# A change to a kernel

A Trainium2 kernel in raw Bass. Each change is traced through the code before it is run; then its result is given, and at the end why.

## The inputs

The reference program's inputs, by name, type and shape:

~~~text
L0_attn_x: float32 [1, 2048, 128]
L0_attn_Wqkv: float32 [128, 384]
L0_attn_bqkv: float32 [384]
L0_attn_Wout: float32 [128, 128]
L0_attn_bout: float32 [128]
L0_ffn_W_up: float32 [64, 1024]
L0_ffn_A_up: float32 [64, 64, 32]
L0_ffn_B_up: float32 [64, 64, 32]
L0_ffn_scale_up: float32 [1]
L0_ffn_bias_up: float32 [4096]
L0_ffn_W_down: float32 [64, 4096]
L0_ffn_A_down: float32 [64, 32, 64]
L0_ffn_B_down: float32 [64, 32, 64]
L0_ffn_scale_down: float32 [1]
L0_ffn_bias_down: float32 [1024]
L1_attn_W_in: float32 [512, 128]
L1_attn_conv_w: float32 [256, 1, 4]
L1_attn_conv_b: float32 [256]
L1_attn_W_B: float32 [64, 256]
L1_attn_W_C: float32 [256, 64]
L1_attn_D_param: float32 [256]
L1_attn_W_out: float32 [128, 256]
L1_attn_ln_gamma: float32 [128]
L1_attn_ln_beta: float32 [128]
L1_ffn_phi_w: float32 [2048, 128]
L1_ffn_phi_b: float32 [2048]
L1_ffn_expert_w: float32 [64, 128, 128]
L1_ffn_expert_b: float32 [64, 128]
~~~

## The kernel

This version passes the check below. Parts that the changes do not touch are left out, as marked.

~~~python
from contextlib import ExitStack
import numpy as np
import concourse.bass as bass
from concourse import mybir
F32 = mybir.dt.float32
BF16 = mybir.dt.bfloat16
I32 = mybir.dt.int32
U32 = mybir.dt.uint32
ALU = mybir.AluOpType
ACT = mybir.ActivationFunctionType
AX_X = mybir.AxisListType.X
P = 128
# ... lines 13 to 32 left out
            self.cleared.append(self.nc.alloc_semaphore(name=f"{self.tag}_{name}"))
            return self.cleared[-1]
        return self.ctx.enter_context(self.nc.semaphore(f"{self.tag}_{name}"))
class Norm:
    def __init__(self, nc, a, name, nt, in_psum=False):
        self.nc, self.nt = nc, nt
        self.dve_tiles = range(0, nt // 2) if in_psum else range(0, nt, 2)
        self.act_tiles = range(nt // 2, nt) if in_psum else range(1, nt, 2)
        self.stats = a.sb(f"{name}_stats", [P, nt, 6])
        self.tmp = a.sb(f"{name}_tmp", [P, 8, nt])
        self.chain = Count(a.sem(f"{name}_chain"))
        self.var_ready = a.sem(f"{name}_var")
        self.std_ready = a.sem(f"{name}_std")
        self.factors = a.sem(f"{name}_factors")
        self.by_dve = a.sem(f"{name}_by_dve")
        self.by_act = a.sem(f"{name}_by_act")
    def tile_stats(self, t, src):
        self.chain.up(self.nc.vector.bn_stats(self.stats[:, t, :], src))
    def variance(self, dve, t0=0, t1=None):
        t1 = self.nt if t1 is None else t1
        v, tmp, st = self.nc.vector, self.tmp, self.stats
        col = lambda k: tmp[:, k, t0:t1]
        self.chain.settle(dve)
        me, mo, se, so = (st[:, t0:t1, k] for k in (1, 4, 2, 5))
        v.tensor_tensor(col(0), me, mo, ALU.add)
        v.tensor_tensor(col(1), me, mo, ALU.subtract)
        self.chain.up(v.tensor_tensor(col(3), se, so, ALU.add))
        self.chain.settle(dve)
        v.tensor_scalar(col(2), col(0), 0.5, None, ALU.mult)
        self.chain.up(v.scalar_tensor_tensor(out=col(4), in0=col(1), scalar=0.25, in1=col(1), op0=ALU.mult, op1=ALU.mult))
        self.chain.up(v.tensor_scalar(col(3), col(3), 1.0 / P, EPS, ALU.mult, ALU.add))
        self.chain.settle(dve)
        v.tensor_tensor(col(5), col(3), col(4), ALU.add).then_inc(self.var_ready, 1)
    def invert(self, dve, t0=0, t1=None, mark=0):
        t1 = self.nt if t1 is None else t1
        v = self.nc.vector
        col = lambda k: self.tmp[:, k, t0:t1]
        dve.wait_ge(self.std_ready, mark + 1)
        self.chain.up(v.reciprocal(col(6), col(7)))
        self.chain.settle(dve)
        v.scalar_tensor_tensor(out=col(1), in0=col(2), scalar=-1.0, in1=col(6), op0=ALU.mult, op1=ALU.mult).then_inc(self.factors, 1)
    def finish(self, dve, t0=0, t1=None, mark=0):
        self.variance(dve, t0, t1)
        self.invert(dve, t0, t1, mark)
    def root(self, act, t0=0, t1=None, mark=0):
        t1 = self.nt if t1 is None else t1
        act.wait_ge(self.var_ready, mark + 1)
        self.nc.scalar.activation(self.tmp[:, 7, t0:t1], self.tmp[:, 5, t0:t1], ACT.Sqrt).then_inc(self.std_ready, 1)
    def scale(self, t, dst, src):
        return self.nc.vector.tensor_scalar(dst, src, self.tmp[:, 2, t:t + 1], self.tmp[:, 6, t:t + 1],
                                            ALU.subtract, ALU.mult)
def scale_on_dve(ln, dst, src):
    for t in ln.dve_tiles:
        ln.scale(t, dst(t), src(t)).then_inc(ln.by_dve, 1)
def scale_on_act(act, ln, dst, src):
    act.wait_ge(ln.factors, 1)
    for t in ln.act_tiles:
        ln.nc.scalar.activation(dst(t), src(t), ACT.Identity, bias=ln.tmp[:, 1, t:t + 1], scale=ln.tmp[:, 6, t:t + 1]).then_inc(ln.by_act, 1)
def tiles_scaled(eng, ln, n):
    eng.wait_ge(ln.by_dve, n // 2)
    eng.wait_ge(ln.by_act, n // 2)
def add_dve_tiles(dve, ln, x, y, done=None):
    for n, t in enumerate(ln.dve_tiles):
        dve.wait_ge(ln.by_dve, n + 1)
        ins = ln.nc.vector.tensor_tensor(x[:, t, :], x[:, t, :], y(t), ALU.add)
        if done is not None:
            ins.then_inc(done, 1)
def add_act_tiles(pool, ln, x, y, done=None):
    for n, t in enumerate(ln.act_tiles):
        pool.wait_ge(ln.by_act, n + 1)
        ins = ln.nc.gpsimd.tensor_tensor(x[:, t, :], x[:, t, :], y(t), ALU.add)
        if done is not None:
            ins.then_inc(done, 1)
def attention(nc, x, c, d):
    H, DH, T = 16, 8, 2048
    NT = T // P
    NG, GH, NP = 4, 4, 8
    NW = NT + 1
    NU = 8
    FLAG, PARTS = 48, 49
# ... lines 113 to 119 stand in the diff
    with ExitStack() as ctx:
        used = []
        a = Alloc(nc, ctx, "at", used)
        psum = a.ps("psum", [P, 8, 512])
        SN, ST, PV, MISC = 0, 3, 6, 7
        qs = a.sb("q_stack", [P, NP, NW * P], BF16)
        ks = a.sb("k_stack", [P, NP, (NT + 2) * P], BF16)
        v9 = a.sb("v_and_one", [P, NT + 2, H, DH + 1])
        a_t = a.sb("attn_t", [P, NW * P])
        wqkv = a.sb("wqkv", [P, 3 * P])
        bqk = a.sb("bqk", [P, 2])
        bv = a.sb("bv", [P, 1])
        wout = a.sb("wout", [P, P])
        bout = a.sb("bout", [1, P])
        bias = a.sb("bias_row", [1, P])
        bias_parts = a.sb("bias_parts", [1, 3, P], BF16)
        bias_rows = a.sb("bias_rows", [3, P], BF16)
        xn = a.sb("xn", [P, NT, P])
        y = xn
        xt = a.sb("xt", [P, T])
        rest = a.sb("rest", [P, 2, 2, 512])
        part = {k: a.sb(f"part_{k}", [P, 2, T], BF16) for k in "hml"}
        ones = a.sb("ones", [3, (NT + 2) * P], BF16)
        flags = a.sb("flags", [1, (NT + 2) * P], BF16)
        mask = a.sb("mask", [P, 2 * P], BF16)
        spare = a.sb("spare", [P, 1])
        masked = a.sb("masked", [P, len(ON_DVE), 2, 2 * P], BF16)
        nm = a.sb("neg_max", [P, 2, 2, 3, NP])
        m_t = a.sb("neg_max_t", [3 * H, 2, P], BF16)
        e = a.sb("exp", [P, NG, GH, 2, P])
        rec = a.sb("rec", [P, H])
        attn = a.sb("attn", [P, H, DH])
        o_sb = a.sb("values_t", [P, NG, P])
        ln, ln_y = Norm(nc, a, "ln_x", NT), Norm(nc, a, "ln_y", NT)
        x_loaded = [a.sem(f"x_loaded_{k}") for k in range(len(GROUPS))]
        ident_loaded, qk_loaded, out_loaded = a.sem("ident_loaded"), a.sem("qk_loaded"), a.sem("out_loaded")
        pads, ones_filled, flags_filled, rows_in, v9_filled = (a.sem(k) for k in ("pads", "ones_filled", "flags_filled", "rows_in", "v9_filled"))
        consts, pv_zeroed = a.sem("consts"), a.sem("pv_zeroed")
        tp_done, xt_ready, q_done, k_done, v_done, hi_ready, rest_ready, mid_ready, low_ready, v_ready = (a.sem(k) for k in (
            "tp_psum", "xt_ready", "q_psum", "k_psum", "v_psum", "hi_ready", "rest_ready", "mid_ready", "low_ready", "v_ready"))
        stacked = [a.sem(f"stacked_{k}") for k in range(len(STACKS))]
        bias_done, bias_ready, bias_in = a.sem("bias_psum"), a.sem("bias_ready"), a.sem("bias_in")
        sn_done, sn_free, nch, mt_done, mt_ready = (a.sem(k) for k in ("sn_psum", "sn_free", "neg_max_chain", "mt_psum", "mt_ready"))
        proj_done = a.sem("proj_psum")
        nm_in = [a.sem(f"nm_in_{k}") for k in range(2)]
        st_done, exp_done, sel_done, pv_done, o_ready, on_done, rec_ready, norm_done, at_done, at_ready, y_ready = (a.sem(k) for k in (
            "st_psum", "exp_done", "sel_done", "pv_psum", "values_sbuf", "values_psum", "rec_ready", "norm_done", "at_psum", "at_ready", "y_ready"))
        misc_bf = psum[0:3 * H, MISC, 0:64].bitcast(BF16)
        head = lambda m, i: (m % 2, 2 * (m // 2) + i)
        other = lambda m: m ^ 1
        def nat_unit(w, m):
            return NU * w + m
        with nc.Block() as block:
            @block.sync
            def _(sp):
                rows = d["x"].rearrange("(t p) c -> p t c", p=P)
                sp.dma_start(x[:, 0:4, :], rows[:, 0:4, :]).then_inc(x_loaded[0], 16)
                sp.dma_start(c["ident"][:, :], d["ident"]).then_inc(ident_loaded, 16)
                sp.dma_start(wqkv[:, :], d["wqkv"]).then_inc(qk_loaded, 16)
                sp.dma_start(bqk[:, :], d["bqk"]).then_inc(qk_loaded, 16)
                for k in (1, 2):
                    t0, t1 = GROUPS[k]
                    sp.dma_start(x[:, t0:t1, :], rows[:, t0:t1, :]).then_inc(x_loaded[k], 16)
                sp.dma_start(bv[:, :], d["bv"]).then_inc(out_loaded, 16)
                sp.dma_start(wout[:, :], d["wout"]).then_inc(out_loaded, 16)
                sp.dma_start(bout[:, :], d["bout"].rearrange("(a n) -> a n", a=1)).then_inc(out_loaded, 16)
                sp.wait_ge(ones_filled, 1)
                sp.wait_ge(pads, 1)
                sp.wait_ge(flags_filled, 1)
                for half in range(2):
                    p0 = 64 * half
                    sp.dma_start(ks[p0 + FLAG:p0 + FLAG + 1, :, :], flags[:, :].unsqueeze(1).broadcast_to([1, NP, (NT + 2) * P])).then_inc(rows_in, 16)
                    sp.dma_start(ks[p0 + PARTS:p0 + PARTS + 3, :, :], ones[:, :].unsqueeze(1).broadcast_to([3, NP, (NT + 2) * P])).then_inc(rows_in, 16)
                    sp.dma_start(qs[p0 + FLAG:p0 + FLAG + 1, :, :], ones[0:1, 0:NW * P].unsqueeze(1).broadcast_to([1, NP, NW * P])).then_inc(rows_in, 16)
                def stack(group, kind):
                    r0, r1 = STACKS[group]
                    sp.wait_ge({"h": hi_ready, "m": mid_ready, "l": low_ready}[kind], 2 * r1 // 512)
                    for which, (dst, terms, pad) in enumerate(((qs, TERMS_Q, 64), (ks, TERMS_K, P))):
                        for n, k in enumerate(terms):
                            if k == kind:
# ... lines 200 to 209 stand in the diff
            def _(g):
                nc.gpsimd.memset(flags[:, P:(NT + 1) * P], 0.0)
                nc.gpsimd.memset(flags[:, 0:P], NEG)
                nc.gpsimd.memset(flags[:, (NT + 1) * P:], NEG).then_inc(flags_filled, 1)
                nc.gpsimd.memset(qs[:, :, 0:64], 0.0)
                nc.gpsimd.memset(qs[:, :, NT * P + 64:], 0.0)
                nc.gpsimd.memset(ks[:, :, 0:P], 0.0)
                nc.gpsimd.memset(ks[:, :, (NT + 1) * P:], 0.0).then_inc(pads, 1)
                ch = Count(consts)
                nc.gpsimd.memset(c["identb"][:, :], 0.0)
                ch.up(nc.gpsimd.memset(mask[:, :], 0.0))
                ch.settle(g)
                ch.up(nc.gpsimd.affine_select(out=c["identb"][:, :], in_=c["identb"][:, :], compare_op=ALU.not_equal,
                                              fill=1.0, base=0, pattern=[[-1, P]], channel_multiplier=1))
                ch.up(nc.gpsimd.affine_select(out=mask[:, :], in_=mask[:, :], compare_op=ALU.is_ge, fill=NEG, base=0, pattern=[[1, 2 * P]], channel_multiplier=-1))
                ch.settle(g)
                ch.up(nc.gpsimd.affine_select(out=mask[:, :], in_=mask[:, :], compare_op=ALU.is_ge, fill=NEG, base=P, pattern=[[-1, 2 * P]], channel_multiplier=1))
                def parts(w):
                    g.wait_ge(sn_free, NU * w + NU)
                    t = nm[:, w % 2]
                    high = lambda k: t[:, :, k, :].bitcast(BF16).rearrange("p r (h b) -> p r h b", b=2)[:, :, :, 1]
                    nc.gpsimd.tensor_tensor(t[:, :, 1, :], t[:, :, 0, :], high(0), ALU.subtract).then_inc(nch, 1)
                    g.wait_ge(nch, 2 * w + 1)
                    nc.gpsimd.tensor_tensor(t[:, :, 2, :], t[:, :, 1, :], high(1), ALU.subtract).then_inc(nch, 1)
                parts(0)
                parts(1)
                for w in range(NW):
                    for gr in range(NG):
                        g.wait_ge(exp_done, NU * w + 2 * gr + 2)
                        nc.gpsimd.affine_select(out=e[:, gr, :, 0, :], in_=e[:, gr, :, 0, :], compare_op=ALU.is_ge,
                                                fill=0.0, base=0, pattern=[[0, GH], [-1, P]], channel_multiplier=1)
                        nc.gpsimd.affine_select(out=e[:, gr, :, 1, :], in_=e[:, gr, :, 1, :], compare_op=ALU.is_ge,
                                                fill=0.0, base=0, pattern=[[0, GH], [1, P]], channel_multiplier=-1).then_inc(sel_done, 1)
                    if w + 2 < NW:
                        parts(w + 2)
                for t in range(0, 12):
                    if t < 6:
                        g.wait_ge(ln_y.by_dve, t + 1)
                    else:
                        g.wait_ge(ln_y.by_act, t - 5)
                    nc.gpsimd.tensor_tensor(x[:, t, :], x[:, t, :], y[:, t, :], ALU.add)
            @block.vector
            def _(dve):
                v = nc.vector
                v.memset(v9[:, :, :, :], 1.0).then_inc(v9_filled, 1)
                v.memset(ones[:, :], 1.0).then_inc(ones_filled, 1)
                def scale_x(t0, t1):
                    for t in range(t0, t1, 2):
                        ln.scale(t, xn[:, t, :], x[:, t, :]).then_inc(ln.by_dve, 1)
                def stats(k):
                    dve.wait_ge(x_loaded[k], 16)
                    for t in range(*GROUPS[k]):
                        ln.tile_stats(t, x[:, t, :])
                    ln.variance(dve, *GROUPS[k])
                def split(ch):
                    r0, r1 = CHUNKS[ch]
                    n = r1 - r0
                    for w in range(2):
                        src = psum[:, (2, 4)[w] + ch % 2, 0:n]
                        dve.wait_ge(hi_ready, 2 * ch + w + 1)
                        if ch >= 2:
                            dve.wait_ge(low_ready, 2 * ch + w - 3)
                        v.scalar_tensor_tensor(out=rest[:, ch % 2, w, 0:n], in0=src, scalar=bqk[:, w:w + 1], in1=part["h"][:, w, r0:r1],
                                               op0=ALU.add, op1=ALU.subtract).then_inc(rest_ready, 1)
                    for w in range(2):
                        dve.wait_ge(mid_ready, 2 * ch + w + 1)
                        v.tensor_tensor(part["l"][:, w, r0:r1], rest[:, ch % 2, w, 0:n], part["m"][:, w, r0:r1], ALU.subtract).then_inc(low_ready, 1)
                def maxima(w, m):
                    n = nat_unit(w, m)
                    if m == 0 and w >= 2:
                        dve.wait_ge(mt_done, w - 1)
                    dve.wait_ge(sn_done, n + 1)
                    r, j = head(other(m), 0)
                    if m in ON_DVE:
                        if w >= 1:
                            dve.wait_ge(sn_free, NU * (w - 1) + m + 1)
                        for i in range(2):
                            last = v.tensor_tensor_reduce(out=masked[:, ON_DVE.index(m), i, :], in0=psum[:, SN + n % 3, 256 * i:256 * i + 256], in1=mask[:, :], scale=-1.0, scalar=3.0e38,
                                                          op0=ALU.add, op1=ALU.min, accum_out=nm[:, w % 2, r, 0, j + i:j + i + 1])
                        last.then_inc(sn_free, 1)
# ... lines 290 to 314 left out
                for ch in range(1, NCH):
# ... lines 316 to 325 left out
                dve.wait_ge(v_ready, NCH)
                v.memset(psum[:, PV, :], 0.0).then_inc(pv_zeroed, 1)
                dve.wait_ge(consts, 4)
# ... lines 329 to 331 left out
                for s in range(NW):
                    for m in range(NU):
                        if s + 2 < NW:
# ... lines 335 to 339 left out
                    if s == NW - 2:
# ... lines 341 to 345 left out
                norm(NW - 1)
# ... lines 347 to 356 left out
            @block.scalar
            def _(act):
                def scale_x(k):
                    act.wait_ge(ln.factors, k + 1)
                    for t in range(GROUPS[k][0] + 1, GROUPS[k][1], 2):
                        nc.scalar.activation(xn[:, t, :], x[:, t, :], ACT.Identity, bias=ln.tmp[:, 1, t:t + 1], scale=ln.tmp[:, 6, t:t + 1]).then_inc(ln.by_act, 1)
                def take_x(ch):
                    r0, r1 = CHUNKS[ch]
                    act.wait_ge(tp_done, ch + 1)
                    nc.scalar.copy(xt[:, r0:r1], psum[:, ch % 2, 0:r1 - r0]).then_inc(xt_ready, 1)
                def high(ch):
                    r0, r1 = CHUNKS[ch]
                    for w in range(2):
                        act.wait_ge((q_done, k_done)[w], ch + 1)
                        nc.scalar.activation(part["h"][:, w, r0:r1], psum[:, (2, 4)[w] + ch % 2, 0:r1 - r0], ACT.Identity, bias=bqk[:, w:w + 1], scale=1.0).then_inc(hi_ready, 1)
                def middle(ch):
                    r0, r1 = CHUNKS[ch]
                    for w in range(2):
                        act.wait_ge(rest_ready, 2 * ch + w + 1)
                        nc.scalar.copy(part["m"][:, w, r0:r1], rest[:, ch % 2, w, 0:r1 - r0]).then_inc(mid_ready, 1)
                def take_v(ch):
                    r0, r1 = CHUNKS[ch]
                    act.wait_ge(v_done, ch + 1)
                    if ch == 0:
                        act.wait_ge(v9_filled, 1)
                    nc.scalar.copy(v9[:, 1 + r0 // P:1 + r1 // P, :, 0:DH], psum[:, 6 + ch % 2, 0:r1 - r0].rearrange("p (t h e) -> p t h e", h=H, e=DH)).then_inc(v_ready, 1)
                ln.root(act, *GROUPS[0], 0)
                scale_x(0)
                take_x(0)
                ln.root(act, *GROUPS[1], 1)
                act.wait_ge(qk_loaded, 32)
                high(0)
                scale_x(1)
                middle(0)
                take_x(1)
                ln.root(act, *GROUPS[2], 2)
                take_v(0)
                high(1)
                scale_x(2)
                middle(1)
                for ch in range(2, NCH):
                    take_x(ch)
                    take_v(ch - 1)
                    high(ch)
                    middle(ch)
                take_v(NCH - 1)
                def exps(w, m):
                    n = NU * w + m
                    act.wait_ge(st_done, n + 1)
                    if w >= 1:
                        act.wait_ge(pv_done, NG * (w - 1) + m // 2 + 1)
                    nc.scalar.activation(e[:, m // 2, 2 * (m % 2):2 * (m % 2) + 2, :, :].rearrange("p h j q -> p (h j q)"), psum[:, ST + n % 3, :], ACT.Exp, scale=scale).then_inc(exp_done, 1)
                def take_maxima(w):
                    act.wait_ge(mt_done, w + 1)
                    if w >= 2:
                        act.wait_ge(nm_in[w % 2], 32 * (w // 2))
                    nc.scalar.copy(m_t[:, w % 2, :], misc_bf).then_inc(mt_ready, 1)
                    act.wait_ge(mt_ready, w + 1)
                    for half in range(2):
                        p0 = 64 * half + PARTS
                        act.dma_start(qs[p0:p0 + 3, :, w * P:w * P + P], m_t[24 * half:24 * half + 24, w % 2, :]).then_inc(nm_in[w % 2], 16)
                def take_values(w):
                    act.wait_ge(pv_done, NG * w + NG)
                    if w >= 1:
                        act.wait_ge(on_done, w)
                    nc.scalar.copy(o_sb[:, :, :].rearrange("p g q -> p (g q)"), psum[:, PV, :]).then_inc(o_ready, 1)
                def take_attn(w):
                    act.wait_ge(at_done, w + 1)
                    nc.scalar.copy(a_t[:, w * P:w * P + P], psum[:, MISC, 0:P]).then_inc(at_ready, 1)
                def scale_y(t0, t1):
                    for t in range(t0, t1):
                        nc.scalar.activation(y[:, t, :], y[:, t, :], ACT.Identity, bias=ln_y.tmp[:, 1, t:t + 1], scale=ln_y.tmp[:, 6, t:t + 1]).then_inc(ln_y.by_act, 1)
                def take_y(t):
                    act.wait_ge(proj_done, t + 1)
                    nc.scalar.copy(y[:, t, :], psum[:, MISC, P:2 * P]).then_inc(y_ready, 1)
                take_maxima(0)
                for s in range(NW):
                    for m in range(NU):
                        exps(s, m)
                        if m == 1 and s >= 2:
# ... lines 437 to 443 stand in the diff
                    if s == NW - 2:
                        ln_y.root(act, 0, 12, 0)
                take_attn(NW - 2)
                act.wait_ge(ln_y.factors, 1)
                scale_y(6, 12)
                nc.scalar.activation(spare[:, :], ln_y.tmp[:, 5, 0:1], ACT.Sqrt)
                take_values(NW - 1)
                take_y(NT - 2)
                take_attn(NW - 1)
                take_y(NT - 1)
                ln_y.root(act, 12, NT, 1)
                act.wait_ge(ln_y.factors, 2)
                scale_y(14, NT)
            @block.tensor
            def _(pe):
                def keep_warm(n, bank=5):
                    for _ in range(n):
                        nc.tensor.matmul(psum[:, bank, :].rearrange("p (k n) -> p k n", k=4), c["identb"][:, :], c["identb"][:, :].unsqueeze(1).broadcast_to([P, 4, P]), start=True, stop=True)
                def transposes(ch):
                    r0, r1 = CHUNKS[ch]
                    tiles_scaled(pe, ln, r1 // P)
                    if ch >= 2:
                        pe.wait_ge(xt_ready, ch - 1)
                    for t in range(r0 // P, r1 // P):
                        last = nc.tensor.transpose(psum[:, ch % 2, P * t - r0:P * t - r0 + P], xn[:, t, :], c["ident"][:, :])
                    last.then_inc(tp_done, 1)
                def project_qk(ch):
                    r0, r1 = CHUNKS[ch]
                    pe.wait_ge(xt_ready, ch + 1)
                    for w in range(2):
                        if ch >= 2:
                            pe.wait_ge(rest_ready, 2 * ch + w - 3)
                        nc.tensor.matmul(psum[:, (2, 4)[w] + ch % 2, 0:r1 - r0], wqkv[:, w * P:w * P + P], xt[:, r0:r1], start=True, stop=True).then_inc((q_done, k_done)[w], 1)
                def project_v(ch):
                    r0, r1 = CHUNKS[ch]
                    if ch >= 2:
                        pe.wait_ge(v_ready, ch - 1)
                    for t in range(r0 // P, r1 // P):
                        last = nc.tensor.matmul(psum[:, 6 + ch % 2, P * t - r0:P * t - r0 + P], xt[:, P * t:P * t + P], wqkv[:, 2 * P:3 * P], start=True, stop=True)
                    last.then_inc(v_done, 1)
                def open_natural(w, m):
                    n = nat_unit(w, m)
                    if m == 0:
                        last_tile = min(w + 1, NT)
                        for ch, (r0, r1) in enumerate(STACKS):
                            if r0 < last_tile * P <= r1:
                                pe.wait_ge(stacked[ch], 16 * 24)
                    if n >= 3:
                        pe.wait_ge(sn_free, n - 2)
                    if m not in ON_DVE:
                        nc.tensor.matmul(psum[:, SN + n % 3, :].rearrange("p (i k) -> p i k", i=2), c["identb"][:, :], mask[:, :].unsqueeze(1).broadcast_to([P, 2, 2 * P]), start=True, stop=False)
                def natural(w, m, i):
                    n = nat_unit(w, m)
                    r, j = head(other(m), i)
                    rows = slice(64 * r, 64 * r + PARTS)
                    return nc.tensor.matmul(psum[:, SN + n % 3, 256 * i:256 * i + 256], qs[rows, j, w * P:w * P + P], ks[rows, j, w * P:w * P + 2 * P], start=(m in ON_DVE), stop=(m in ON_DVE or i == 1))
                def open_transposed(w, m):
                    n = NU * w + m
                    if m == 0:
                        pe.wait_ge(nm_in[w % 2], 32 * (w // 2 + 1))
                    if n >= 3:
                        pe.wait_ge(exp_done, n - 2)
                def transposed(w, m, i, b):
                    n = NU * w + m
                    r, j = head(m, i)
                    rows = slice(64 * r, 64 * r + PARTS + 3)
                    return nc.tensor.matmul(psum[:, ST + n % 3, 256 * i + P * b:256 * i + P * b + P], ks[rows, j, (w + b) * P:(w + b) * P + P], qs[rows, j, w * P:w * P + P], start=True, stop=True)
                def naturals(w, m):
                    open_natural(w, m)
                    natural(w, m, 0)
                    natural(w, m, 1).then_inc(sn_done, 1)
                def scores(s, m):
                    open_transposed(s, m)
                    if s + 2 < NW:
                        open_natural(s + 2, m)
                    else:
                        pe.wait_ge(sn_free, NU * NW)
                        keep_warm(1, SN + m % 3)
                    for i in range(2):
                        if s + 2 < NW:
                            n = natural(s + 2, m, i)
                        for b in range(2):
                            t = transposed(s, m, i, b)
                    t.then_inc(st_done, 1)
                    if s + 2 < NW:
                        n.then_inc(sn_done, 1)
# ... lines 530 to 535 stand in the diff
                            h = GH * g + 2 * (k % 2) + k // 2
                            last = nc.tensor.matmul(psum[32 * k:32 * k + DH + 1, PV, P * g:P * g + P], v9[:, w + b, h, :], e[:, g, k, b, :], start=(b == 0), stop=(b == 1))
                    last.then_inc(pv_done, 1)
                def maxima_t(w):
                    pe.wait_ge(nch, 2 * w + 2)
                    if w == 1:
                        pe.wait_ge(mt_ready, 1)
                    if w >= 3:
                        pe.wait_ge(at_ready, w - 2)
                    nc.tensor.transpose(misc_bf, nm[:, w % 2, :, :, :].rearrange("p r k h -> p (r k h)").bitcast(BF16).rearrange("p (n b) -> p n b", b=2)[:, :, 1], c["identb"][:, :]).then_inc(mt_done, 1)
                def values_nat(w):
                    pe.wait_ge(o_ready, w + 1)
                    pe.wait_ge(mt_ready, min(w + 3, NW))
                    if w >= 2:
                        pe.wait_ge(y_ready, w - 1)
                    for g in range(NG):
                        last = nc.tensor.transpose(psum[:, MISC, P * g:P * g + P], o_sb[:, g, :], c["ident"][:, :])
                    last.then_inc(on_done, 1)
                def attn_t(w):
                    pe.wait_ge(norm_done, w + 1)
                    nc.tensor.transpose(psum[:, MISC, 0:P], attn[:, :, :].rearrange("p h d -> p (h d)"), c["ident"][:, :]).then_inc(at_done, 1)
                def project(t):
                    pe.wait_ge(at_ready, t + 2)
                    pe.wait_ge(mt_ready, min(t + 5, NW))
                    if t == 0:
                        pe.wait_ge(bias_in, 16)
                    col = 64 + P * t
                    nc.tensor.matmul(psum[:, MISC, P:2 * P], ones[:, 0:P], bias_rows[:, :], start=True, stop=False)
                    nc.tensor.matmul(psum[:, MISC, P:2 * P], a_t[:, col:col + P], wout[:, :], start=False, stop=True).then_inc(proj_done, 1)
                pe.wait_ge(ident_loaded, 16)
                transposes(0)
                pe.wait_ge(qk_loaded, 32)
                project_qk(0)
                transposes(1)
                project_v(0)
                project_qk(1)
                for ch in range(2, NCH):
                    transposes(ch)
# ... lines 574 to 579 stand in the diff
                pe.wait_ge(xt_ready, NCH)
                pe.wait_ge(rest_ready, 2 * NCH)
# ... lines 582 to 588 stand in the diff
                        keep_warm(1, ST + m % 3)
                        if w == 1 and m == 1:
                            maxima_t(0)
                for s in range(NW):
                    for m in range(NU):
                        scores(s, m)
                        if m == 0 and s >= 1:
                            values(s - 1, 2)
                        if m == 1 and s >= 2:
# ... lines 598 to 604 stand in the diff
                        if m == 5 and s >= 3:
                            project(s - 3)
                        if m == 6:
                            values(s, 1)
                        if m == 7 and s >= 1:
                            values_nat(s - 1)
                attn_t(NW - 2)
                values(NW - 1, 2)
                keep_warm(4, SN)
                values(NW - 1, 3)
                project(NT - 2)
                keep_warm(3, SN)
                values_nat(NW - 1)
                keep_warm(4, SN)
                attn_t(NW - 1)
                keep_warm(2, SN)
                project(NT - 1)
        nc.clear_and_free_semaphores(used)
        nc.all_engine_barrier()
def kmoe(nc, x, c, d):
    T, R, E, D1, F1, K = 256, 8, 64, 32, 64, 2
    NT, G, N, W = 16, 64, 128, 512
    NB, UB = 4, 16
    NCH, ND = 8, 8
    with ExitStack() as ctx:
        a = Alloc(nc, ctx, "ff")
        psum = a.ps("psum", [P, 8, W])
        h = a.sb("h", [P, F1, N])
        x4 = a.sb("x_blocks", [P, G, P])
        gb = a.sb("b_taken", [P, G * P])
        ga = a.sb("a_taken", [P, G * P])
        tb = a.sb("b_up", [P, F1, 2 * D1])
        ta = a.sb("a_up", [P, F1, 2 * D1])
        wup = a.sb("w_up", [P, R, E])
        wdn = a.sb("w_down", [P, F1, E])
        bias_up = a.sb("bias_up", [P, F1])
        bias_dn = a.sb("bias_down", [P, D1])
        scales = a.sb("scales", [P, 2])
        ids = a.sb("expert_ids", [P, E])
        halves = a.sb("half_sum", [P, E])
        zeros = a.sb("zeros", [P, P])
        lg = a.sb("logits", [P, 2, E])
        lgt = a.sb("logits_t", [P, 2, N])
        mx = a.sb("top_values", [P, 2, 8])
        ix = a.sb("top_index", [P, 2, 8], U32)
        ef = a.sb("experts", [P, 2, K])
        dv = a.sb("gap", [P, 2])
        ev = a.sb("gap_exp", [P, 2])
        pr = a.sb("probs", [P, K, 2])
        oh = a.sb("one_hot", [P, 2, 2, 2, E])
        oht = a.sb("one_hot_t", [P, 2, 2, N])
        yb = a.sb("y_block", [P, 2, 8, 2, D1])
        ln, ln_y = Norm(nc, a, "ln_x", NT), Norm(nc, a, "ln_y", NT)
        flat = h[:, :, :].rearrange("p o n -> p (o n)")
        xt = flat[:, 0:T * R]
        xn = flat[:, T * R:2 * T * R].rearrange("p (t n) -> p t n", t=NT)
        gb_up = gb[:, :].rearrange("p (g k n) -> p g k n", k=K, n=F1)
        ga_up = ga[:, :].rearrange("p (g k n) -> p g k n", k=K, n=F1)
        gb_dn = gb[:, :].rearrange("p (n k b) -> p n k b", k=K, b=D1)
        ga_dn = ga[:, :].rearrange("p (n k b) -> p n k b", k=K, b=D1)
        tb_flat, ta_flat = tb[:, :, :].rearrange("p n j -> p (n j)"), ta[:, :, :].rearrange("p n j -> p (n j)")
        z = ta_flat.rearrange("p (u g k n) -> p u g k n", u=2, g=16, k=K)
        vs = ta_flat.rearrange("p (u s n k b) -> p u s n k b", u=4, s=2, n=8, k=K)
        bdn = tb_flat[:, 0:D1 * F1].rearrange("p (b n) -> p b n", b=D1)
        adn = tb_flat[:, D1 * F1:].rearrange("p (b n) -> p b n", b=D1)
        y_rows = x4[:, 0:NT, :]
        oht_up = oht[:, :, :, :].rearrange("p a k (m g) -> p a k m g", m=2)
        up_loaded, small_loaded, b_loaded, a_loaded, wdn_loaded, dn_loaded = (a.sem(k) for k in (
            "w_up_loaded", "small_loaded", "b_up_loaded", "a_up_loaded", "w_down_loaded", "down_loaded"))
        zero_ready, x4_zero, x4_part, halves_ready = (a.sem(k) for k in ("zeros_ready", "x_blocks_zero", "x_blocks_part", "half_sum_ready"))
        tp_done, xt_act, xt_dve, lg_done = (a.sem(k) for k in ("xt_psum", "xt_by_act", "xt_by_dve", "logits_psum"))
        rch = Count(a.sem("route_chain"))
        gap_ready, exp_ready, oh_ready, oh_tp, oht_act, oht_dve = (a.sem(k) for k in (
            "gap_ready", "gap_exp_ready", "one_hot_ready", "one_hot_psum", "one_hot_t_by_act", "one_hot_t_by_dve"))
        got, took_act, took_dve = (a.sem(k) for k in ("taken_psum", "taken_by_act", "taken_by_dve"))
        z_done, z_ready, h_done, hb_ready, gelu_done = (a.sem(k) for k in ("z_psum", "z_ready", "h_psum", "h_biased", "gelu_done"))
        lgt_done, lgt_act, lgt_dve, lg_nat = (a.sem(k) for k in ("logits_t_psum", "logits_t_by_act", "logits_t_by_dve", "logits_nat_psum"))
        got_dn, dn_act, dn_dve = (a.sem(k) for k in ("down_taken_psum", "down_taken_by_act", "down_taken_by_dve"))
        v_done, v_ready, y_done, y_ready, nat_done, y_added = (a.sem(k) for k in ("v_psum", "v_ready", "y_psum", "y_ready", "y_rows_psum", "y_added"))
        def up_evac(u):
# ... lines 685 to 692 left out
        with nc.Block() as block:
# ... lines 694 to 718 left out
            def _(dve):
# ... lines 720 to 767 left out
                route(0, psum[:, 4, 0:2 * E].rearrange("p (t e) -> p t e", t=2), lambda kind, k, t: oh[:, kind, k, t, :])
# ... lines 769 to 783 left out
                route(1, psum[:, 4, 0:2 * E].rearrange("p (t e) -> p t e", t=2), lambda kind, k, s: oh[:, kind, s, k, :])
# ... lines 785 to 899 left out
            def _(pe):
                t_ = nc.tensor
                def keep_warm(n):
                    for _ in range(n):
                        t_.matmul(psum[:, 7, :].rearrange("p (k n) -> p k n", k=4), c["identb"][:, :], c["identb"][:, :].unsqueeze(1).broadcast_to([P, 4, P]), start=True, stop=True)
                keep_warm(13)
                for ch in range(4):
# ... lines 907 to 910 left out
                    if ch % 2 == 1:
                        keep_warm(3)
# ... lines 913 to 920 left out
                def route(n):
                    for kind in range(2):
                        keep_warm((8, 3)[kind])
                        pe.wait_ge(oh_ready, 2 * n + kind + 1)
                        for m in range(2):
                            last = t_.transpose(psum[:, 5 + kind, P * m:P * m + P], oh[:, kind, m, :, :].rearrange("p k e -> p (k e)"), c["ident"][:, :])
# ... lines 927 to 1051 left out
                for ch in range(NCH):
                    second_down(ch)
                    if ch + 2 < NCH:
# ... lines 1055 to 1058 left out
def ssm(nc, x, c, d, s):
    T, NT, NC, W = 2048, 16, 4, 512
    NB, S, K = 2, 64, 4
    with ExitStack() as ctx:
# ... lines 1063 to 1084 left out
        loaded, tp_done, xt_ready = (a.sem(s) for s in ("loaded", "tp_done", "xt_ready"))
# ... lines 1086 to 1094 left out
        with nc.Block() as block:
# ... lines 1096 to 1106 left out
            def _(pe):
# ... lines 1108 to 1113 left out
                def project(ch):
                    pe.wait_ge(xt_ready, ch + 1)
# ... lines 1116 to 1143 left out
                pe.wait_ge(xt_ready, NC)
# ... lines 1145 to 1159 left out
            def _(act):
                ln_x.root(act)
                scale_on_act(act, ln_x, lambda t: xn[:, t, :], lambda t: x[:, t, :])
                for ch in range(NC):
                    act.wait_ge(tp_done, ch + 1)
                    nc.scalar.copy(xt[:, W * ch:W * ch + W], psum[:, 4 + ch, :]).then_inc(xt_ready, 1)
# ... lines 1166 to 1301 left out
def soft_moe(nc, x, c, d, s, out):
    T, NT, NE, NS, NL = 2048, 16, 64, 32, 2
    W = 512
    SL = NE * NS
    HALF = SL // 2
    U = 2 * NT
    NJ, NCH = SL // P, T // W
    NC = NJ * NCH
    LEAD = 24
    with ExitStack() as ctx:
# ... lines 1312 to 1337 left out
        tp_done, xt_ready, l_done, lc_ready, slot_maxed, maxed, sub_done, exp_done, summed, r_ready, d_ready, x_done = (a.sem(k) for k in (
            "tp_done", "xt_ready", "l_psum", "l_ready", "slot_maxed", "maxed", "sub_done", "exp_done", "summed", "r_ready", "d_ready", "x_psum"))
# ... lines 1340 to 1352 left out
        with nc.Block() as block:
            @block.sync
            def _(sp):
# ... lines 1356 to 1358 left out
                for ch in range(NCH - 1):
# ... lines 1360 to 1363 left out
                sp.wait_ge(o_ready, NCH)
                store(14, 16)
                sp.wait_ge(stored, 16 * (NCH + 1))
# ... lines 1367 to 1404 left out
            def _(pe):
# ... lines 1406 to 1410 left out
                def logits(u):
                    z, hf = u // 2, u % 2
                    if z % 4 == 0 and hf == 0:
                        pe.wait_ge(xt_ready, z // 4 + 1)
# ... lines 1415 to 1419 left out
                def gather(u):
                    z, hf = u // 2, u % 2
                    if u == 0:
                        pe.wait_ge(xt_ready, 4)
# ... lines 1424 to 1543 left out
                for m in range(NC):
                    if n < NC:
                        ahead(1)
                    if m == NC - LEAD:
                        total(NCH - 1)
                    if m == NC - LEAD + 2:
                        spread(NCH - 1)
# ... lines 1551 to 1553 left out
                out_natural(NCH - 1)
            @block.scalar
            def _(act):
                def scale_x(tiles, group):
                    act.wait_ge(ln.factors, group + 1)
                    for t in tiles:
                        nc.scalar.activation(xn[:, t, :], x[:, t, :], ACT.Identity, bias=ln.tmp[:, 1, t:t + 1], scale=ln.tmp[:, 6, t:t + 1]).then_inc(ln.by_act, 1)
                def take_x(q):
                    act.wait_ge(tp_done, q + 1)
                    nc.scalar.activation(xt[:, W * q:W * q + W], psum[:, 4 + q, :], ACT.Identity, bias=s["one"][:, 0:1], scale=1.0).then_inc(xt_ready, 1)
# ... lines 1564 to 1622 left out
                for ch in range(2, NCH):
# ... lines 1624 to 1626 left out
            def _(dve):
# ... lines 1628 to 1720 left out
                for ch in range(NCH):
# ... lines 1722 to 1726 left out
                finish(NCH - 1)
                dve.wait_ge(ln_o.by_dve, NT - 2)
                v.tensor_tensor(x[:, 12:14, :], x[:, 12:14, :], y[:, 12:14, :], ALU.add).then_inc(o_last, 1)
def sandwich(nc, args, out):
    with ExitStack() as ctx:
        a = Alloc(nc, ctx, "all")
        x = a.sb("x", [P, 16, P])
        consts = dict(ident=a.sb("ident", [P, P]), identb=a.sb("ident_bf16", [P, P], BF16))
        attention(nc, x, consts, args)
        kmoe(nc, x, consts, args)
# ... lines 1737 to 1740 left out
        ssm(nc, x, consts, args, slots)
        soft_moe(nc, x, consts, args, slots, out)
def kernel(**inputs):
# ... lines 1744 to 1751 left out
    laid = {
# ... lines 1753 to 1756 left out
        "bqk": np.stack([first["bqkv"][128 * k:128 * k + 128].reshape(8, 2, 8).transpose(1, 2, 0).reshape(128) for k in range(2)], axis=1),
# ... lines 1758 to 1785 left out
    for name, v in laid.items():
        arrays["in_" + name] = np.ascontiguousarray(v)
        args[name] = nc.dram_tensor("in_" + name, v.shape, F32, kind="ExternalInput").ap()
    out = nc.dram_tensor("out_rows", [2048, 128], F32, kind="ExternalOutput").ap()
# ... lines 1790 to 1792 left out
~~~

## The check

Each version is built for the chip and then run in the instruction-level simulator with its race detector on. The run must end, and the outputs must be finite and agree with the reference within bounds. A version can fail by a data race, a semaphore race, a deadlock, NaN or inf, wrong values, a read of memory that it has not written, or a refusal by the build. The simulator fills memory that was never written with NaN and refuses most reads of bytes that still belong to an earlier tile.

## Change 1, to the kernel above

~~~diff
--- before.py
+++ after.py
@@ -113,7 +113,7 @@
     ON_DVE = (0, 2, 4, 6)
     TERMS_Q, TERMS_K = "hhhmml", "hmlhmh"
     CHUNKS = ((0, 512), (512, 1024), (1024, 1536), (1536, 2048))
-    STACKS = ((0, 512), (512, 2048))
+    STACKS = CHUNKS
     GROUPS = ((0, 4), (4, 8), (8, NT))
     NCH = len(CHUNKS)
     scale = DH ** -0.5
@@ -200,10 +200,9 @@
                                 for half in range(2):
                                     p0 = 64 * half + DH * n
                                     sp.dma_start(dst[p0:p0 + DH, :, pad + r0:pad + r1], part[k][64 * half:64 * half + 64, which, r0:r1]).then_inc(stacked[group], 16)
-                for kind in "hml":
-                    stack(0, kind)
-                for kind in "hml":
-                    stack(1, kind)
+                for group in range(len(STACKS)):
+                    for kind in "hml":
+                        stack(group, kind)
                 sp.wait_ge(bias_ready, 6)
                 sp.dma_start(bias_rows[:, :], bias_parts[:, :, :].rearrange("a k n -> a (k n)")).then_inc(bias_in, 16)
             @block.gpsimd
@@ -437,7 +436,7 @@
                             take_attn(s - 2)
                         if m == 2 and s >= 1:
                             take_values(s - 1)
-                        if m == 3 and s + 1 < NW:
+                        if m == (3 if s >= 2 else 1) and s + 1 < NW:
                             take_maxima(s + 1)
                         if m == 5 and s >= 3:
                             take_y(s - 3)
@@ -530,6 +529,8 @@
                 def values(w, g):
                     if g == 0 and w >= 1:
                         pe.wait_ge(o_ready, w)
+                    if g == 0 and w == 0:
+                        pe.wait_ge(pv_zeroed, 1)
                     pe.wait_ge(sel_done, NG * w + g + 1)
                     for b in range(2):
                         for k in range(GH):
@@ -574,6 +575,9 @@
                     project_v(ch - 1)
                     project_qk(ch)
                 project_v(NCH - 1)
+                pe.wait_ge(xt_ready, NCH)
+                pe.wait_ge(consts, 4)
+                keep_warm(8, 0)
                 pe.wait_ge(out_loaded, 48)
                 pe.wait_ge(v_ready, NCH)
                 nc.tensor.matmul(psum[0:1, 7, 0:P], bv[:, 0:1], wout[:, :], start=True, stop=True).then_inc(bias_done, 1)
@@ -582,7 +586,6 @@
                 pe.wait_ge(consts, 4)
                 pe.wait_ge(pads, 1)
                 pe.wait_ge(rows_in, 96)
-                pe.wait_ge(pv_zeroed, 1)
                 for w in range(2):
                     for m in range(NU):
                         naturals(w, m)
@@ -598,7 +601,7 @@
                             attn_t(s - 2)
                         if m == 2 and s >= 1:
                             values(s - 1, 3)
-                        if m == 3 and s + 1 < NW:
+                        if m == (3 if s >= 2 else 1) and s + 1 < NW:
                             maxima_t(s + 1)
                         if m == 4:
                             values(s, 0)
~~~

### Trace

1. The diff, in order.
 - `STACKS = CHUNKS`: four groups, not two; touches the `stacked` list, the stack DMAs into `qs` and `ks`, and the `stacked[ch]` waits.
 - SP: `stack` is issued group by group, kinds "h", "m", "l" inside.
 - ACT: `take_maxima(s + 1)` moves from m == 3 to m == 1 for s = 0 and 1 (MISC bank 7, `m_t`, `nm_in`).
 - PE `values`: a wait on `pv_zeroed` for w = 0, g = 0.
 - PE: waits on `xt_ready` and `consts`, then `keep_warm(8, 0)` on bank 0.
 - PE: the `pv_zeroed` wait ahead of the naturals goes.
 - PE: `maxima_t(s + 1)` moves to m == 1 for s = 0 and 1.

2. Stack counts. `stacked` is built over `range(len(STACKS))`, so four semaphores. "hhhmml" and "hmlhmh" each hold three h, two m, one l: 12 terms, two halves, 24 DMAs per group. The wait `16 * 24` = 384 is the full count of each one. No two groups share a semaphore, so early completions of one DMA cannot stand in for another group, as the Trainium skill's DMA page warns. Two more semaphores bring `attention` to roughly 61, and the core has 256.

3. Is `part` written before each DMA reads it? The wait is `2 * r1 // 512`: 2, 4, 6, 8 for groups 0 to 3. `high(ch)` raises `hi_ready` twice per chunk, `middle` and the low part of `split` likewise. Group 1 "l" waits `low_ready` 4, met after chunk 1. The columns r0:r1 are that chunk alone, and no line writes them again. Closed.

4. Can SP now block a producer? `high` needs `q_done`/`k_done`, `middle` needs `rest_ready`, `split` needs `hi_ready` and `mid_ready`. None depends on a stack DMA. `out_loaded` DMAs come earlier in SP order. `bias_in` is still last, and PE first needs it in `project(0)` at s = 3; by then stacks 0 and 1 are required and stacks 2 and 3 only need chunk work already past. No cycle.

5. Does each window wait for its groups? Window w reads `ks` columns w·128 to w·128+256, which with a pad of 128 are tokens up to (w+1)·128; `qs` with a pad of 64 reaches w·128+64.
 - w = 0: last_tile 1, 128 lies in (0, 512], group 0.
 - w = 3: 512, still group 0; keys end at 512.
 - w = 4: 640, group 1; its older keys 384 to 512 are group 0, already waited.
 - w = 8: 1152, group 2. w = 12: 1664, group 3. w = 16: min(17, 16) gives 2048, group 3.
 `transposed(s, ...)` reads window s, which the natural pass opened two windows before. Stack DMAs still in flight write columns beyond the ones read. The ACT DMAs write rows 49 to 51 of each half, while stack rows end at 47. Closed.

6. `maxima_t(1)` at s = 0, m = 1 waits `nch` 4. GpSimd runs `parts(0)` and `parts(1)` ahead of its loop; `parts(1)` waits `sn_free` 16. All sixteen naturals are issued in the PE prelude. The DVE calls that answer them are in left-out lines. However, `open_natural(2, 1)`, n = 17, already waits `sn_free` 15, and the last unit (1, 7) needs only its own matmul. It also waits `mt_ready` 1, from `take_maxima(0)` ahead of the ACT loop. ACT after `exps(0, 1)` waits `mt_done` 2, which PE raises after `scores(0, 1)`. The two queues match.

7. `maxima_t(2)` at s = 1, m = 1 waits `nch` 6, so `parts(2)`: `sn_free` 24 and all of GpSimd's w = 0 selections, `exp_done` 8. `scores(0, 7)` and `exps(0, 7)` sit in s = 0 on both queues. `naturals` of window 2 are issued in s = 0. DVE `maxima(2, 0)` waits `mt_done` 1 only. No norm can be due in DVE's s = 0, because the first `values_nat` is at s = 1, m = 7. Before `maxima_t(2)`, PE issues `values(0, 2)`, needing `sel_done` 3, and `scores(1, 1)`, needing `exp_done` 7. ACT reaches `take_maxima(2)` after `exps(1, 1)`, whose `pv_done` 1 comes from `values(0, 0)` at s = 0, m = 4. No cycle.

8. Does `maxima_t(2)` overwrite MISC while ACT still copies window 1? It has no `mt_ready` wait of its own: w == 1 and w >= 3 are the guarded cases. Yet `open_transposed(1, 0)` waits `nm_in[1]` 32, and those DMAs are issued after `act.wait_ge(mt_ready, 2)`. That is at m = 0, ahead of m = 1, so the copy has completed. The other MISC users start with `values_nat(0)` at s = 1, m = 7, which waits `mt_ready` 3. Closed.

9. The buffers behind the move. `m_t` slot 0 for w = 2 is guarded by `nm_in[0]` 32. `nm` slot 1 is rewritten by `maxima(3, 0)` after `mt_done` 2, and slot 0 by `maxima(4, 0)` after `mt_done` 3. From s = 2 both queues use m == 3 as before, where `maxima_t(3)` waits `at_ready` 1, produced at m = 1 of s = 2.

10. What else did the removed `pv_zeroed` wait order? Naturals use banks 0 to 2, keep-warms 3 to 5. Banks 0 and 1 were read by ACT's `take_x`: `xt_ready` 4. Banks 2 to 5 were read by ACT's `high` and DVE's subtraction: `rest_ready` 8, each increment behind a `hi_ready` wait. Bank 6's first PE write after the memset is `values(0, 0)`, which now has the wait; later `values` follow it in the PE queue. `v9` is ordered by `v_ready` 4, behind `v9_filled`. Bank 7's bias row: its DVE reader is in left-out lines; the next bank 7 write, `maxima_t(0)`, goes through `nch` 2 and `sn_free` 8 on DVE, and not through `pv_zeroed`.

11. `keep_warm(8, 0)` writes all of bank 0. The last reader there is `take_x(2)`, covered by `xt_ready` 4. `identb` is complete at `consts` 4: four `ch.up` calls, the second of which is its `affine_select`. GpSimd waits on nobody before that. The operands are bf16 in SBUF and the output is 512 fp32, one bank. Later units in bank 0 begin with `start=True` on their first matmul, so no warm-up sum remains; the PSUM page gives that clearing. No engine reads bank 0 between.

12. Does DVE's memset of bank 6 meet PE or ACT there? It follows `v_ready` 4, hence all `project_v` and `take_v` on that bank. PE stays off bank 6 until `values(0, 0)`. The memset also precedes the maxima on DVE, and PE reaches m = 4 without being needed by it, so the moved wait cannot hang.

13. Weighing. No fault was found in counts, order or buffers. The riskiest new access is the earlier `maxima_t(2)` write of MISC, closed by `pe.wait_ge(nm_in[w % 2], 32 * (w // 2 + 1))` at s = 1, m = 0. The remaining doubt is the left-out DVE lines around the bias and the first maxima. The forecast is a pass.

Verdict before the run: it passes the check (chance of passing: 90 in 100).

### Result

The version passed the check.

## Why change 1 passed

A near version failed with a data race:

~~~text
RaceCondition: Single-core race (core 0)
READ(all_ident_bf16) without proper synchronization with prior op WRITE(all_ident_bf16) which is Pool instruction #15, but this READ is only synchronized with Pool instructions through #4.
Prior Instruction I-192 :  PL TensorScalarAffineSelect out=[dt.bfloat16@all_ident_bf16_set:[[128, 128], [1, 128]]] in=[R[Pool_val_1065353216_193], dt.bfloat16@all_ident_bf16_set:[[128, 128], [1, 128]]] base=0 pattern=[[-1, 128]] channel_multiplier=1 compare_op=AluOpType.not_equal fill_value=nan  update:S[at_consts]++1
[cut]
~~~

From that version to this one:

~~~diff
--- before.py
+++ after.py
@@ -577,4 +577,5 @@
                 project_v(NCH - 1)
                 pe.wait_ge(xt_ready, NCH)
+                pe.wait_ge(consts, 4)
                 keep_warm(8, 0)
                 pe.wait_ge(out_loaded, 48)
~~~

The easiest place to break is the added `keep_warm(8, 0)`. Its matmuls read `c["identb"]` as both operands. GpSimd writes that tile with a `memset` and then the `not_equal` `affine_select`, and no earlier printed PE wait orders those writes before the read. The added `pe.wait_ge(consts, 4)` does: four `ch.up` calls raise `consts`, so 4 includes that select.

The near version differs by that line alone. Its message names I-192, the Pool `TensorScalarAffineSelect` on `all_ident_bf16`, updating `at_consts`, Pool instruction #15, while the read is synchronized only through #4. The reader's entry is cut; it is likely a matmul of `keep_warm(8, 0)`. The old `pe.wait_ge(consts, 4)` ahead of the naturals comes later in the PE stream and cannot protect an earlier read. Before the change it stood ahead of the first printed `identb` read on PE in attention.

The rule is that engines order with each other only through semaphores; the skill's architecture page states it and the message applies it. Bank 0 itself is safe through `xt_ready`, NCH = 4, which covers the last `take_x` read. The moved `pv_zeroed` wait still precedes `values(0, 0)`, and `nm_in[1]` 32 covers the earlier `maxima_t(2)`.

The trace in hindsight. The forecast was right. Step 11 decided it: it named `identb`, counted four `ch.up` calls and tied `consts` 4 to the select, which is what the near version lacks. Step 13 ranked the `maxima_t(2)` write as riskier; its closing wait, `nm_in[1]` 32, recounts correctly.
Step 7 is false where it says "waits `mt_done` 1 only": `maxima(2, 0)` also waits `sn_done` 17 and, since 0 is in `ON_DVE`, `sn_free` 9. `sn_free` 9 comes from window 1's first unit and `sn_done` 17 from window 2's own natural, issued in `scores(0, 0)`; neither waits on `maxima_t(2)`, so its no-cycle finding stands.
Steps 6, 7, 10 and 12 lean on left-out DVE lines. The pass settles, for the simulator, the doubts over the bias row in bank 7 and the first maxima; behaviour on a chip is not run.

To carry over. When warm-up matmuls are inserted earlier in the PE stream, check their operands as well as their output bank: the wait for the engine that builds the operand tile must stand before the first of them, not at its old place further down.
